# A change to a kernel

A Trainium2 kernel in raw Bass. Each change is traced through the code before it is run; then its result is given, and at the end why.

## The inputs

From the reference program:

~~~python
kernel_name = 'mk_early_fusion_embed_d2_tok_img1024_r4_9e9d65'
~~~

The reference program's inputs, by name, type and shape:

~~~text
x: float32 [32, 3, 128, 128]
x_txt: int32 [32, 128]
L0_tok_W: float32 [768, 256]
L0_tok_b: float32 [256]
L0_txt_weight: float32 [50257, 256]
L0_attn_wq: float32 [256, 256]
L0_attn_wk: float32 [256, 256]
L0_attn_wv: float32 [256, 256]
L0_ffn_w_up: float32 [1024, 256]
L0_ffn_w_down: float32 [256, 1024]
L1_attn_omega: float32 [1, 1, 512]
L1_attn_Win: float32 [1024, 256]
L1_attn_Wl: float32 [512, 512]
L1_attn_bl: float32 [512]
L1_attn_Wv: float32 [512, 512]
L1_attn_bv: float32 [512]
L1_attn_Wout: float32 [256, 512]
L1_ffn_router_indices: int32 [512, 2]
L1_ffn_routing_weights: float32 [512, 8]
L1_ffn_gate_up_proj: float32 [8, 256, 512]
L1_ffn_gate_up_proj_bias: float32 [8, 512]
L1_ffn_down_proj: float32 [8, 256, 256]
L1_ffn_down_proj_bias: float32 [8, 256]
~~~

## The kernel

This version passes the check below. Parts that the changes do not touch are left out, as marked.

~~~python
from contextlib import ExitStack
import concourse.bass as bass
from concourse import mybir
ALU = mybir.AluOpType
ACT = mybir.ActivationFunctionType
F32 = mybir.dt.float32
F32R = mybir.dt.float32r
I32 = mybir.dt.int32
U32 = mybir.dt.uint32
AX_X = mybir.AxisListType.X
P = 128
NB = 32
D = 256
DC = D // P
N_IMG = 64
# ... lines 16 to 21 left out
G = NB // 2
# ... lines 23 to 29 left out
MASKED = -3.0e38
E_N = 8
MT = 512
# ... lines 33 to 43 left out
def part_a(nc, W, io, consts):
    with ExitStack() as ctx:
# ... lines 46 to 74 left out
        stats2, moments2 = sb("ln2_stats", [P, TILES, 6]), sb("ln2_moments", [P, TILES, 2])
        pair, roots = sb("ln2_pair", [P, 2, TILES]), sb("ln2_roots", [P, 2, TILES])
        den2, scale2 = sb("ln2_den", [P, TILES]), sb("ln2_scale", [P, TILES])
        xn2 = sb("x2_normed", [P, TILES, D])
        x2_h, x2_l = sb("x2T_hi", [P, DC, GT], F32R), sb("x2T_lo", [P, DC, GT], F32R)
        act = sb("gelu_out", [P, DEEP, GT])
        sq = sb("gelu_sq", [P, DEEP, GT])
        warm, warm_gelu = sb("exp_table_warm", [P, 1]), sb("gelu_table_warm", [P, 1])
        sqsum = sb("gelu_sq_sum", [P, GT])
        act_h, act_l = sb("gelu_hi", [P, FC, GT], F32R), sb("gelu_lo", [P, FC, GT], F32R)
        flat_act = act[:].rearrange("p a b -> p (a b)")
        wq, wk = (flat_act[:, i * DC * D:(i + 1) * DC * D].rearrange("p (a b) -> p a b", a=DC) for i in range(2))
        tern_tmp = sq[:].rearrange("p a b -> p (a b)")[:, 0:1024]
        vec, soft = sb("channel_vectors", [P, 3, IC]), sb("softplus", [P, 7, IC])
        ms, rms = sb("rms_mean", [P, TILES]), sb("rms_root", [P, TILES])
        rden, rscale = sb("rms_den", [P, TILES]), sb("rms_scale", [P, TILES])
        ps = W.ps
        XT = ps[:, 0:2, :]
        SC = ps[:, 2:4, :].rearrange("p a b -> p (a b)")
        VO = ps[:, 4:6, :].rearrange("p a b -> p (a b)")
        MERGED = ps[:, 4, :].rearrange("p (a b) -> p a b", a=DC)
        ident, ones, halfpow = consts.ident, consts.ones, consts.halfpow
        s = {}
        for name in """tern_in0 tern_in1 stage_in0 stage_in1 stage_in2 ids_in0 ids_in1 w_hi w_lo w_abs_parts w_abs w_alpha w_alpha_ps w_sum w_sign const_in mask_zero mask_ready
                merge_ps qk_in qk_ready
                patch_in patch_hi patch_lo tok_done emb_img text_in0 text_in1 ln_stats ln_aggr ln_ve ln_rstd ln_out xT_done
                x_hi x_lo t_done t_hi t_lo v_done v_hi v_lo score_done max_done negmax_done exp_done pT_done pT_hi
                pT_lo pv_done rinv_done h1_done ln2_stats ln2_aggr ln2_pair ln2_roots ln2_den ln2_scale ln2_out
                x2T_done x2_hi x2_lo up_done gelu_done sq_done ffn_hi ffn_hi_s ffn_lo ffn_lo_v sqsum_done ss_done ms_done rms_done
                warmed gelu_warmed rden_done rscale_done down_done h2_done stored
                vec_in c1 c2 c3 c4 c5 c6 c7 c8 rows_out raw_in nat_ps nat_ready""".split():
            s[name] = sem("A_" + name)
        def flat(t):
            return t[:].rearrange("p a b -> p (a b)")
        chunks = []
        for src, hi, lo in ((io["tokW"], tok_h, tok_l), (io["wvT"], wv_h, wv_l)):
            cols = flat(hi).shape[1]
            for a in range(0, cols, 1024):
                b = min(cols, a + 1024)
                chunks.append((src[:, a:b], flat(hi)[:, a:b], flat(lo)[:, a:b], b - a))
        tern = [(io["upT"], 0, flat(up_w)), (io["downT"], 1, flat(dn_w))]
        block = ctx.enter_context(nc.Block())
        order = """ids_load exp gelu_table tok merge pT up.0 up.1 patch_split patch_load emb pT_split root1 gelu.0 gelu.1 v
                v_split apply1 qk_split abs_down up.2 up.3 gelu.2 add.1 up.4 pv gelu.3 add.2 xT gelu.4 up.5 x_split tern_up.0
                gelu.5 up.6 add.3 up.7 gelu.6 gelu.7 exp_table t h1 root2 gather t_split tern_up.1 tern_down.0 tern_down.1 add.4 add.5
                down.0 down.1 score scale2 add.6 add.7 x2T down.2 max ss x2_split rscale
                h2.0 h2.1 h2.2""".split()
        order = [(w.split(".")[0], int((w + ".0").split(".")[1])) for w in order]
        offset = {"turn_win": 0, "fold": 0, "up": 0, "gelu": 0, "add": 0, "down": 0, "ss": 0, "rscale": 0, "h2": 0, "tok": 2, "emb": 2, "root1": 2, "apply1": 2,
                  "xT": 2, "x_split": 2, "t": 2, "t_split": 2, "score": 2, "max": 2, "abs_down": 1, "tern_up": 2, "tern_down": 1, "merge": 2, "qk_split": 2, "patch_load": 4, "ids_load": 3,
                  "patch_split": 3, "gather": 3}
# ... lines 126 to 132 stand in the diff
            order_last.insert(at, ("fold", m))
        def run(eng, piece, prepare=None):
            def step(g, sl, half, order=order):
                if prepare is not None and isinstance(g, int):
                    prepare(g)
                for kind, k in order:
                    off = offset.get(kind, 1)
                    if not isinstance(g, int) or 0 <= g + off < G:
                        piece(kind, k, g + off, (sl + off) % 2, half + (sl + off) // 2)
            for g in (-4, -3, -2, -1, 0, 1):
                step(g, g % 2, g // 2)
            with eng.Fori(1, G // 2 - 2) as half_:
                step(2 * half_, 0, half_)
                step(2 * half_ + 1, 1, half_)
            for g in range(G - 4, G):
                step(g, g % 2, g // 2, order_last if g == G - 1 else order)
        chunks_of = {-3: (0, 1)}
        def existing(n):
            return min(n + 1, G) if isinstance(n, int) else n + 1
        lo_vector = ()
        hi_scalar = (5, 6, 7)
        lo_pool = [k for k in range(FC) if k not in lo_vector]
        last_lo_vector = (1, 3, 5, 7)
        def wait_lo(eng, n, k):
            if k < 0:
                n, k = n - 1, k + FC
            if isinstance(n, int) and n < 0:
                return
            if isinstance(n, int) and n == G - 1:
                if k in last_lo_vector:
                    eng.wait_ge(s["ffn_lo_v"], last_lo_vector.index(k) + 1)
                else:
                    eng.wait_ge(s["ffn_lo"], FC * n + k // 2 + 1)
            elif k in lo_vector:
                eng.wait_ge(s["ffn_lo_v"], len(lo_vector) * n + lo_vector.index(k) + 1)
            else:
                eng.wait_ge(s["ffn_lo"], len(lo_pool) * n + lo_pool.index(k) + 1)
        stage_in = [s["stage_in0"], s["stage_in1"], s["stage_in2"]]
        text_in = [s["text_in0"], s["text_in1"]]
        ids_in = [s["ids_in0"], s["ids_in1"]]
        stage_at = (0, 1024, 1536)
        raw_tern = [W.raw_l[:].rearrange("p a b -> p (a b)"), W.raw_v[:].rearrange("p a b -> p (a b)")]
        tern_in = [s["tern_in0"], s["tern_in1"]]
        @block.sync
        def _(sp):
            def prepare(g):
                if g == -4:
                    sp.dma_start(ids[:, 0, :], io["ids"][0]).then_inc(ids_in[0], 16)
                if g == G - 4:
                    sp.dma_start(vec[:], io["vectors"]).then_inc(s["vec_in"], 16)
                if g == G - 1:
# ... lines 184 to 186 left out
                if g == G - 4:
# ... lines 188 to 219 left out
            sp.wait_ge(s["stored"], 64 * G)
        @block.gpsimd
        def _(pool):
            nc.gpsimd.memset(mask[:], 0.0).then_inc(s["mask_zero"], 1)
            pool.wait_ge(s["mask_zero"], 1)
            nc.gpsimd.affine_select(out=mask[:, 0, :], in_=mask[:, 0, :], compare_op=ALU.is_ge, fill=MASKED,
                                    base=0, pattern=[[-1, D]], channel_multiplier=1).then_inc(s["mask_zero"], 1)
            pool.wait_ge(s["mask_zero"], 2)
            nc.gpsimd.affine_select(out=mask[:, 0, 0:N_IMG], in_=mask[:, 0, 0:N_IMG], compare_op=ALU.is_ge,
                                    fill=MASKED, base=N_IMG - 1, pattern=[[0, N_IMG]],
                                    channel_multiplier=-1).then_inc(s["mask_zero"], 1)
            nc.gpsimd.memset(mask[:, 1, N_IMG:2 * N_IMG], MASKED)
            nc.gpsimd.memset(mask[:, 2, 0:N_IMG], MASKED)
            nc.gpsimd.affine_select(out=mask[:, 1:3, P:2 * P], in_=mask[:, 1:3, P:2 * P], compare_op=ALU.is_ge,
                                    fill=MASKED, base=0, pattern=[[0, 2], [-1, P]],
                                    channel_multiplier=1).then_inc(s["mask_ready"], 1)
# ... lines 236 to 251 left out
            def piece(kind, k, n, sl, half):
                if kind == "gather" and not (isinstance(n, int) and n == 0):
                    gather(n, sl, half)
                if kind == "gelu" and k in lo_pool and not (isinstance(n, int) and n == G - 1 and k in last_lo_vector):
# ... lines 256 to 287 left out
        def _(sc):
# ... lines 289 to 309 left out
            def piece(kind, k, n, sl, half):
# ... lines 311 to 329 left out
                if kind == "turn_win":
# ... lines 331 to 334 left out
                if kind == "exp_table" and isinstance(n, int) and n == G - 1:
                    sc.wait_ge(s["c1"], 1)
                    nc.scalar.activation(soft[:, 1, :], soft[:, 0, :], ACT.Exp, scale=-1.0).then_inc(s["c2"], 1)
                    sc.wait_ge(s["c3"], 1)
                    nc.scalar.activation(soft[:, 3, :], soft[:, 2, :], ACT.Ln).then_inc(s["c4"], 1)
                    wait(sc, s["gelu_warmed"], G)
                    nc.scalar.activation(warm_gelu[:], ones[:, 0:1], ACT.Gelu)
                elif kind == "exp_table":
                    wait(sc, s["warmed"], n)
                    nc.scalar.activation(warm[:], ones[:, 0:1], ACT.Exp).then_inc(s["warmed"], 1)
                if kind == "gelu_table":
                    wait(sc, s["gelu_warmed"], n)
                    nc.scalar.activation(warm_gelu[:], ones[:, 0:1], ACT.Gelu).then_inc(s["gelu_warmed"], 1)
                if kind == "exp":
                    sc.wait_ge(s["negmax_done"], n + 1)
                    wait(sc, s["rinv_done"], n)
                    for i in range(TILES):
                        last = nc.scalar.activation(prob[:, i, :], prob[:, i, :], ACT.Exp, bias=negmax[:, i:i + 1],
# ... lines 353 to 370 left out
        def _(v):
# ... lines 372 to 421 left out
            def prepare(g):
                if g == G - 2:
                    softplus_arg()
                if g == G - 1:
# ... lines 426 to 445 left out
            def piece(kind, k, n, sl, half):
# ... lines 447 to 452 left out
                if kind == "gelu" and isinstance(n, int) and n == G - 1 and k in last_lo_vector:
# ... lines 454 to 460 left out
                if kind == "add" and isinstance(n, int) and n == G - 1:
# ... lines 462 to 478 left out
                if kind == "x2_split":
                    lo(x2_l[:], XT[:, :, 0:GT], x2_h[:].bitcast(F32), s["x2_hi"], s["x2_lo"], n)
# ... lines 481 to 557 left out
                if kind == "scale2":
                    if isinstance(n, int) and n == G - 1:
# ... lines 560 to 580 left out
        def _(pe):
            def product(out, terms):
                for n, (a, b) in enumerate(terms):
# ... lines 584 to 596 left out
            fill = {("tok", 0): 40, ("xT", 0): 16, ("t", 0): 10, ("score", 0): 10, ("pv", 0): 10, ("xT", 1): 4,
                    ("t", 1): 10, ("score", 1): 10}
            def piece(kind, k, n, sl, half):
                if isinstance(n, int):
                    for _ in range(fill.get((kind, n), 0)):
# ... lines 602 to 609 left out
                if kind in ("x_split", "tern_down") and isinstance(n, int) and n == 0 and k == 0:
                    q = ("x_split", "tern_down").index(kind)
                    pe.wait_ge(s["w_abs"], q + 1)
                    nc.tensor.matmul(ps[:, 7, q:q + 1], ones[:], absum[:, q:q + 1], start=True,
                                     stop=True).then_inc(s["w_alpha_ps"], 1)
                if kind == "up":
                    if k < 2:
                        wait(pe, s["h2_done"], TILES * n - 1 + k)
                        pe.wait_ge(s["x2_lo"], n + 1)
                        if isinstance(n, int) and n == 0 and k == 0:
                            pe.wait_ge(s["w_sum"], 2)
                    else:
                        pe.wait_ge(s["gelu_done"], FC * n + k - 1)
                    w = up_w[:]
                    product(ps[:, 6 + k % 2, 0:GT],
                            [(w[:, kk, k * P:(k + 1) * P], x[:, kk, :]) for kk in range(DC) for x in (x2_h, x2_l)]
                            ).then_inc(s["up_done"], 1)
                if kind == "down":
                    if k < 2:
                        pe.wait_ge(s["gelu_done"], FC * n + 7)
                    else:
                        pe.wait_ge(s["gelu_done"], FC * n + FC)
                    for c in range(FC):
                        if k == 0:
                            if c == 0 and isinstance(n, int) and n == 0:
                                pe.wait_ge(s["w_sum"], 4)
                            wait_lo(pe, n, c)
                        for x in (act_h, act_l):
                            last = nc.tensor.matmul(ps[:, 6 + k // 2, (k % 2) * D:(k % 2 + 1) * D],
                                                    x[:, c, k * P:(k + 1) * P], dn_w[:, c, :],
                                                    start=(c == 0 and x is act_h), stop=(c == FC - 1 and x is act_l))
                    if k > 0:
                        last.then_inc(s["down_done"], 1)
                if kind == "ss":
                    pe.wait_ge(s["sqsum_done"], (FC - 1) * (n + 1))
                    pe.wait_ge(s["h1_done"], existing(n + 1))
                    for i in range(TILES):
                        last = nc.tensor.matmul(ps[:, 5, D + i:D + i + 1], sqsum[:, i * P:(i + 1) * P], ones[:, 0:1],
                                                start=True, stop=True)
                    last.then_inc(s["ss_done"], 1)
                if kind == "tok":
                    pe.wait_ge(s["patch_lo"], n + 1)
                    wait(pe, s["max_done"], n)
                    if isinstance(n, int) and n == 0:
                        pe.wait_ge(s["w_lo"], 2)
                    product(ps[:, 2, 0:D], three(lambda c: pat_h[:, c, :], lambda c: pat_l[:, c, :],
                                                 lambda c: tok_h[:, c, :], lambda c: tok_l[:, c, :],
                                                 range(KPC))).then_inc(s["tok_done"], 1)
                if kind == "turn_win":
                    pe.wait_ge(s["raw_in"], 48)
                    pe.wait_ge(s["h1_done"], G)
                    for m in range(IC):
                        for c in range(DC):
                            last = nc.tensor.transpose(ps[:, (4, 2)[m // 2], (m % 2) * D + c * P:(m % 2) * D + (c + 1) * P],
                                                       W.raw_in[:, c, m * P:(m + 1) * P], ident[:])
                        if m % 2:
                            last.then_inc(s["nat_ps"], 1)
                if kind == "fold":
                    pe.wait_ge(s["nat_ready"], 2)
                    group, m = k // IC, k % IC
                    nc.tensor.matmul(ps[:, group, :], W.nat[:, m, group * P:(group + 1) * P], W.raw_l[:, m, :],
                                     start=(m == 0), stop=(m == IC - 1))
                if kind == "xT":
                    pe.wait_ge(s["ln_out"], n + 1)
                    wait(pe, s["pT_lo"], n)
                    turn(xn, s["xT_done"])
                if kind == "t":
                    pe.wait_ge(s["x_lo"], n + 1)
                    pe.wait_ge(s["emb_img"], n + 1)
                    if isinstance(n, int) and n == 0:
                        pe.wait_ge(s["qk_ready"], 2)
                    for mm in range(DC):
                        last = product(ps[:, 2 + mm, 0:GT],
                                       three(lambda c: qk_h[:, c, mm * P:(mm + 1) * P],
                                             lambda c: qk_l[:, c, mm * P:(mm + 1) * P],
                                             lambda c: xT_h[:, c, :], lambda c: xT_l[:, c, :], range(DC)))
                    last.then_inc(s["t_done"], 1)
                if kind == "v":
                    pe.wait_ge(s["x_lo"], n + 1)
                    wait(pe, s["h1_done"], n)
                    wait(pe, s["ms_done"], n - 1)
                    if isinstance(n, int) and n == 0:
                        pe.wait_ge(s["w_lo"], 3)
                    for i in range(TILES):
                        last = product(VO[:, i * D:(i + 1) * D],
                                       three(lambda c: xT_h[:, c, i * P:(i + 1) * P],
                                             lambda c: xT_l[:, c, i * P:(i + 1) * P],
                                             lambda c: wv_h[:, c, :], lambda c: wv_l[:, c, :], range(DC)))
                    last.then_inc(s["v_done"], 1)
                if kind == "score":
                    pe.wait_ge(s["t_lo"], n + 1)
                    for i in range(TILES):
                        last = product(SC[:, i * D:(i + 1) * D],
                                       three(lambda c: tT_h[:, c, i * P:(i + 1) * P],
                                             lambda c: tT_l[:, c, i * P:(i + 1) * P],
                                             lambda c: keys(xT_h, c, i), lambda c: keys(xT_l, c, i), range(DC)))
                    last.then_inc(s["score_done"], 1)
                if kind == "pT":
                    pe.wait_ge(s["exp_done"], n + 1)
                    wait(pe, s["x2_lo"], n)
                    pairs = ((0, 0), (1, 0), (1, 1), (2, 0), (2, 1))
                    for j, (i, part) in enumerate(pairs):
                        last = nc.tensor.transpose(ps[:, j // 4, (j % 4) * P:(j % 4 + 1) * P],
                                                   prob[:, i, part * P:(part + 1) * P], ident[:])
                    last.then_inc(s["pT_done"], 1)
                if kind == "pv":
                    pe.wait_ge(s["pT_lo"], n + 1)
                    pe.wait_ge(s["v_lo"], n + 1)
                    terms = (((0, 0),), ((1, 0), (2, 1)), ((3, 0), (4, 2)))
                    for i in range(TILES):
                        last = product(VO[:, i * D:(i + 1) * D],
                                       [t for blk, kt in terms[i] for t in (
                                           (pT_h[:, blk, :], v_h[:, kt, :]), (pT_h[:, blk, :], v_l[:, kt, :]),
                                           (pT_l[:, blk, :], v_h[:, kt, :]))])
# ... lines 724 to 729 left out
def part_b(nc, W, E, io, consts):
# ... lines 731 to 733 left out
    with ExitStack() as ctx:
        def sb(name, shape, dt=F32):
            return ctx.enter_context(nc.sbuf_tensor(name, shape, dt))
        ident, ones, halfpow = consts.ident, consts.ones, consts.halfpow
# ... lines 738 to 744 left out
        warm = sb("B_table_warm", [P, 1])
        minus = sb("B_minus_same_batch", [P, P])
# ... lines 747 to 777 left out
        for name in """rows_in wout_in m_ps m_hi m_lo w_hi w_lo minus_zero first_ready first_sum h_zero bias_l bias_v
# ... lines 779 to 816 left out
        def _(sp):
# ... lines 818 to 820 left out
            for j in range(2):
                load(j)
            sp.dma_start(rows[:].rearrange("p k c -> p (k c)"),
                         W.rows.to_broadcast([P, 3 * DI])).then_inc(s["rows_in"], 16)
            sp.dma_start(raw_out[:].rearrange("p a b -> p (a b)"), io["WoutT"]).then_inc(s["wout_in"], 16)
            for j in range(2, 4):
                load(j)
            for sem_ in E.s.values():
                sp.sem_clear(sem_)
            for i in range(FIRST, LAST):
                if i == TT - 18:
                    for a, b in ((E.b_up, io["up_bias"]), (E.b_dn, io["down_bias"])):
                        sp.dma_start(a[:], b).then_inc(E.s["const_in"], 16)
                    for a, b in ((E.picked, io["picked"]), (E.weights, io["routing"])):
                        for q, lo, hi, q_in, lo_in in ((0, 0, P, 0, 0), (2, 0, P, 3, 0), (1, 0, 64, 1, 64), (1, 64, P, 2, 0),
                                                       (3, 0, 64, 1, 0), (3, 64, P, 2, 64)):
                            sp.dma_start(a[lo:hi, q, :], b[lo_in:lo_in + hi - lo, q_in, :]).then_inc(E.s["const_in"], 16)
                    sp.wait_ge(s["w_lo"], 3)
                    sp.wait_ge(s["m_ps"], 2)
                    for e in range(2):
                        sp.dma_start(E.raw[e], io["experts"][e]).then_inc(E.s["raw_in%d" % e], 16)
                if i + 9 in range(TT, TT + 3):
                    q = i + 9 - TT
                    for j in range(28, 32):
                        wait_stored(sp, j)
                    sp.dma_start(E.acc[:, q, :], io["out"][q, 0:P, :]).then_inc(res_in[(TT + q) % 8], 16)
                if i == TT + 1:
                    for j in range(TT - 5, TT - 1):
                        wait_stored(sp, j)
                    for b in range(2):
                        sp.dma_start(E.acc[b * (P // 2):b * (P // 2) + 60, 3, :],
                                     io["out"][b, P:T - 4, :]).then_inc(E.s["h_in"], 16)
                if has(i - 2):
                    j = i - 2
                    wait_stored(sp, j - 4)
                    sp.wait_ge(s["res"], j + 1)
                    if j == TT - 1:
                        for b in range(2):
                            sp.dma_start(E.acc[b * (P // 2) + 60:(b + 1) * (P // 2), 3, :],
                                         res[4 * b:4 * b + 4, j % R_RES, :]).then_inc(E.s["h_in"], 16)
                    sp.dma_start(io["out"][:, 4 * j:4 * j + 4, :], res[:, j % R_RES, :]).then_inc(stored[j % 4], 16)
                if has(i + 9):
                    load(i + 9)
                if has(i + 2):
                    j = i + 2
                    wait(sp, s["y"], j - R_RING + 1)
                    sp.wait_ge(s["u"], j + 1)
                    sp.wait_ge(s["drive"], j + 1)
                    sp.wait_ge(s["gate"], j + 1)
                    for g in range(IC):
                        sp.dma_start(ring[g * NB:(g + 1) * NB, j % R_RING].rearrange("b r w c -> b (r w c)"),
# ... lines 872 to 877 stand in the diff
                pool.wait_ge(s["w_hi"], n + 1)
                nc.gpsimd.tensor_tensor(lo, raw, hi.bitcast(F32), ALU.subtract).then_inc(s["w_lo"], 1)
            for i in range(FIRST, LAST):
                if has(i - 1):
                    j = i - 1
                    pool.wait_ge(s["hs"], j + 1)
                    wait(pool, s["yT"], j - 1)
                    nc.gpsimd.tensor_tensor(y[:, j % 2], ring[:, j % R_RING, :, GATE, :], hs[:, j % 2],
                                            ALU.mult).then_inc(s["y"], 1)
                if has(i + 3):
                    j = i + 3
                    wait(pool, s["u"], j - 1)
                    pool.wait_ge(s["vsq"], j + 1)
                    nc.gpsimd.tensor_tensor(rs[:, j % 2:j % 2 + 1], vv[:, j % 2:j % 2 + 1], halfpow[:, 1, 0:1],
                                            ALU.pow).then_inc(s["rs"], 1)
                if has(i + 1):
                    j = i + 1
                    wait(pool, s["scan"], stepped(4 * (j - 2) + 3) if j >= 2 else 0)
                    wait_arrived(pool, j)
                    nc.gpsimd.tensor_tensor(lu[:, j % 2], ring[:, j % R_RING, :, LAM, :], ring[:, j % R_RING, :, U, :],
                                            ALU.mult).then_inc(s["lu"], 1)
                if has_x(i + 5):
                    j = i + 5
                    pool.wait_ge(s["aggr"], j + 1)
                    nc.gpsimd.tensor_scalar(ve[:], moments[:, 1:2], LN_EPS, None, ALU.add)
                    nc.gpsimd.tensor_scalar(nmean[:], moments[:, 0:1], -1.0, None, ALU.mult).then_inc(s["ve"], 1)
                    wait(pool, s["applied"], j - 1)
                    pool.wait_ge(s["ve"], j + 1)
                    nc.gpsimd.tensor_tensor(rstd[:, j % 2:j % 2 + 1], ve[:], halfpow[:, 1, 0:1],
                                            ALU.pow).then_inc(s["rstd"], 1)
                    pool.wait_ge(s["rstd"], j + 1)
                    nc.gpsimd.tensor_tensor(shift[:, j % 2:j % 2 + 1], nmean[:], rstd[:, j % 2:j % 2 + 1],
                                            ALU.mult).then_inc(s["shift"], 1)
                if i == TT - 10:
                    pool.wait_ge(E.s["w_hi"], 1)
                    nc.gpsimd.tensor_tensor(E.w_l[:], E.raw[0], E.w_h[:].bitcast(F32), ALU.subtract).then_inc(E.s["w_lo"], 1)
# ... lines 914 to 929 stand in the diff
                nc.scalar.activation((l_h, v_h)[n // 2][:, n % 2, :], ps[:, MERGE[n], :], ACT.Copy).then_inc(s["m_hi"], 1)
            merged(0)
# ... lines 932 to 937 stand in the diff
            for i in range(FIRST, LAST):
                if has(i + 2):
                    j = i + 2
                    sc.wait_ge(s["z"], j + 1)
                    wait(sc, s["gate"], j)
                    nc.scalar.activation(th_z[:], ps[:, bank("z", j), :], ACT.Tanh, scale=0.5).then_inc(s["tanh_z"], 1)
                if has(i + 3):
                    j = i + 3
                    wait(sc, s["drive"], j)
                    if j == 0:
                        sc.wait_ge(s["m_lo"], 2)
                    nc.scalar.activation(ps[:, bank("v", j), :], v_row, ACT.Copy).then_inc(s["bias_v"], 1)
                if has(i - 1):
                    j = i - 1
                    sc.wait_ge(s["scan"], decayed(4 * j + 4) if j + 1 < TT else stepped(4 * j + 3))
                    wait(sc, s["y"], j - 1)
                    nc.scalar.activation(hs[:, j % 2].rearrange("p a b -> p (a b)"), ps[:, STATE + j % 2, :],
                                         ACT.Copy).then_inc(s["hs"], 1)
                if has(i + 3):
                    j = i + 3
                    sc.wait_ge(s["l"], j + 1)
                    nc.scalar.activation(ps[:, bank("l", j), :], ps[:, bank("l", j), :], ACT.Tanh,
                                         scale=0.5).then_inc(s["tanh_l"], 1)
                if i == TT - 12:
                    sc.wait_ge(E.s["raw_in0"], 16)
                    nc.scalar.activation(E.w_h[:], E.raw[0], ACT.Copy).then_inc(E.s["w_hi"], 1)
                if has_x(i + 4):
                    j = i + 4
                    wait(sc, s["xT"], j - 1)
                    sc.wait_ge(s["shift"], j + 1)
                    nc.scalar.activation(xn[:, j % 2, :], row_tile(j), ACT.Identity,
                                         scale=rstd[:, j % 2:j % 2 + 1],
                                         bias=shift[:, j % 2:j % 2 + 1]).then_inc(s["applied"], 1)
                if has(i + 3):
                    j = i + 3
                    sc.wait_ge(s["v"], j + 1)
                    wait(sc, s["rs"], j - 1)
                    nc.scalar.activation(junk[:], ps[:, bank("v", j), :], ACT.Square, scale=SQRT_HALF,
                                         accum_out=vv[:, j % 2:j % 2 + 1]).then_inc(s["vsq"], 1)
                if has(i - 1):
                    j = i - 1
                    wait(sc, s["wout"], j - 1)
                    sc.wait_ge(s["yT"], j + 1)
                    nc.scalar.activation(y_h[:, j % 2].rearrange("p a b -> p (a b)"), ps[:, TURN, :],
                                         ACT.Copy).then_inc(s["y_hi"], 1)
                if has_x(i + 4):
                    j = i + 4
                    wait(sc, s["z"], min(j - 1, TT))
                    sc.wait_ge(s["xT"], j + 1)
                    nc.scalar.activation(x_tiles(j)[0], XT, ACT.Copy).then_inc(s["x_hi"], 1)
# ... lines 988 to 996 stand in the diff
                    j = i + 3
                    wait_arrived(sc, j - 2)
                    sc.wait_ge(s["rs"], j + 1)
                    nc.scalar.activation(stage[:, j % 2, U, :], ps[:, bank("v", j), :], ACT.Copy,
                                         scale=rs[:, j % 2:j % 2 + 1]).then_inc(s["u"], 1)
                    sc.wait_ge(s["log_decay"], j + 1)
                    nc.scalar.activation(stage[:, j % 2, LAM, :], u2[:], ACT.Exp).then_inc(s["lam"], 1)
                    if has(j + 1):
                        prefill_l(j + 1)
        @block.vector
        def _(v):
            nc.vector.tensor_reduce(first[:], ident[:, 0:P:4], AX_X, ALU.add).then_inc(s["first_sum"], 1)
            v.wait_ge(s["first_sum"], 1)
            nc.vector.tensor_scalar(first[:], first[:], -1.0, 1.0, ALU.mult, ALU.add).then_inc(s["first_ready"], 1)
            nc.vector.memset(state(-1, 3), 0.0).then_inc(s["h_zero"], 1)
            v.wait_ge(s["h_zero"], 1)
            def merged(n):
                hi, lo = ((l_h, l_l), (v_h, v_l))[n // 2]
                v.wait_ge(s["m_hi"], n + 1)
                nc.vector.tensor_tensor(lo[:, n % 2, :], ps[:, MERGE[n], :], hi[:, n % 2, :].bitcast(F32),
                                        ALU.subtract).then_inc(s["m_lo"], 1)
            merged(0)
            merged(1)
            def ahead(t):
                j, k = t // 4, t % 4
                if k == 0:
                    wait_arrived(v, j)
                    wait(v, s["hs"], j - 1)
                wait(v, s["scan"], stepped(t - 1) if t else 0)
                nc.vector.tensor_tensor_reduce(prod[:], ring[:, j % R_RING, k, U, :], previous(j, k), 1.0, 0.0, ALU.mult,
                                               ALU.add, part[:, t % 2:t % 2 + 1]).then_inc(s["scan"], 1)
                nc.vector.tensor_tensor(state(j, k), ring[:, j % R_RING, k, LAM, :], previous(j, k),
                                        ALU.mult).then_inc(s["scan"], 1)
                v.wait_ge(s["scan"], decayed(t))
                nc.vector.tensor_tensor(state(j, k), state(j, k), ring[:, j % R_RING, k, DRIVE, :],
                                        ALU.subtract).then_inc(s["scan"], 1)
            def step(i, k):
                if not has(i):
                    return
                t = 4 * i + k
                if k == 0:
                    v.wait_ge(s["lu"], i + 1)
                v.wait_ge(s["scan"], driven(t))
                v.wait_ge(s["dot"], t + 1)
                nc.vector.scalar_tensor_tensor(out=state(i, k), in0=lu[:, i % 2, k, :], scalar=dot[:, t % 2:t % 2 + 1],
                                               in1=state(i, k), op0=ALU.mult, op1=ALU.add).then_inc(s["scan"], 1)
                if t + 1 < T:
                    ahead(t + 1)
            for i in range(FIRST, LAST):
                if i == 0:
                    ahead(0)
                step(i, 0)
                if has(i - 2):
                    j = i - 2
                    v.wait_ge(s["wout"], j + 1)
                    nc.vector.scalar_tensor_tensor(out=res[:, j % R_RES, :], in0=ps[:, OUT, 0:D], scalar=0.5,
                                                   in1=res[:, j % R_RES, :], op0=ALU.mult,
                                                   op1=ALU.add).then_inc(s["res"], 1)
                if has(i + 2):
                    j = i + 2
                    v.wait_ge(s["tanh_z"], j + 1)
                    nc.vector.scalar_tensor_tensor(out=stage[:, j % 2, GATE, :], in0=th_z[:], scalar=1.0,
                                                   in1=ps[:, bank("z", j), :], op0=ALU.add,
                                                   op1=ALU.mult).then_inc(s["gate"], 1)
                step(i, 1)
                if has(i + 3):
                    j = i + 3
                    if j == 0:
                        v.wait_ge(s["rows_in"], 16)
                    v.wait_ge(s["tanh_l"], j + 1)
                    wait(v, s["lam"], j)
                    nc.vector.scalar_tensor_tensor(out=u2[:], in0=ps[:, bank("l", j), :], scalar=1.0, in1=sp_row,
                                                   op0=ALU.add, op1=ALU.mult).then_inc(s["log_decay"], 1)
                if has_x(i + 5):
                    j = i + 5
                    wait(v, s["aggr"], j)
                    wait_res_in(v, j)
                    nc.vector.bn_stats(stats[:], row_tile(j)).then_inc(s["stats"], 1)
# ... lines 1075 to 1080 stand in the diff
                    v.wait_ge(s["y_hi"], j + 1)
                    nc.vector.tensor_tensor(y_l[:, j % 2].rearrange("p a b -> p (a b)"), ps[:, TURN, :],
                                            y_h[:, j % 2].rearrange("p a b -> p (a b)").bitcast(F32),
                                            ALU.subtract).then_inc(s["y_lo"], 1)
                if has_x(i + 4):
                    j = i + 4
                    hi_, lo_ = x_tiles(j)
# ... lines 1088 to 1095 stand in the diff
                    v.wait_ge(s["lam"], j + 1)
                    if j == 0:
                        nc.vector.tensor_scalar(stage[:, 0, LAM, :], stage[:, 0, LAM, :], first[:], None,
                                                ALU.mult).then_inc(s["first_ready"], 1)
                        v.wait_ge(s["first_ready"], 2)
                    v.wait_ge(s["xi"], j + 1)
                    nc.vector.scalar_tensor_tensor(out=stage[:, j % 2, DRIVE, :], in0=stage[:, j % 2, LAM, :], scalar=1.0,
                                                   in1=ps[:, bank("xi", j), :], op0=ALU.subtract,
                                                   op1=ALU.mult).then_inc(s["drive"], 1)
        @block.tensor
        def _(pe):
            def merge(n):
                for m in range(IC):
                    last = nc.tensor.matmul(ps[:, MERGE[n], :], nat[:, m, (n % 2) * P:(n % 2 + 1) * P], W.raw_v[:, m, :],
                                            start=(m == 0), stop=(m == IC - 1))
                last.then_inc(s["m_ps"], 1)
            merge(2)
            merge(3)
            def project(out, j, hi, lo, biased=False, ks=range(DC)):
                terms = [t for c in ks for t in ((x_h[:, j % 2, c, :], hi[:, c, :]), (x_h[:, j % 2, c, :], lo[:, c, :]),
                                                 (x_l[:, j % 2, c, :], hi[:, c, :]))]
                for n, (a, b) in enumerate(terms):
                    last = nc.tensor.matmul(out, a, b, start=(not biased and ks[0] == 0 and n == 0),
                                            stop=(ks[-1] == DC - 1 and n == len(terms) - 1),
                                            skip_group_check=biased)
                return last
            def step(i, k):
                if not has(i):
                    return
                t = 4 * i + k
                if t == 0:
                    pe.wait_ge(s["minus_zero"], 8)
                pe.wait_ge(s["scan"], products(t))
                nc.tensor.matmul(dot[:, t % 2:t % 2 + 1], minus[:], part[:, t % 2:t % 2 + 1], start=True,
                                 stop=True).then_inc(s["dot"], 1)
                if i >= TT - 3:
                    pe.wait_ge(s["u"], TT)
                    for _ in range(6):
                        nc.tensor.transpose(ps[:, bank("v", TT - 1), 0:P], ident[:], ident[:])
            def wout(j, first, stop):
                terms = [t for g in range(IC) for t in ((y_h[:, j % 2, g, :], out_h[:, g, :]),
                                                        (y_h[:, j % 2, g, :], out_l[:, g, :]),
                                                        (y_l[:, j % 2, g, :], out_h[:, g, :]))]
                for n in range(first, stop):
                    last = nc.tensor.matmul(ps[:, OUT, 0:D], *terms[n], start=(n == 0), stop=(n == len(terms) - 1))
                if stop == len(terms):
                    last.then_inc(s["wout"], 1)
            parted = (TT - 4, TT - 3)
            for i in range(FIRST, LAST):
                step(i, 0)
                if i - 2 in parted:
                    wout(i - 2, 3, 3 * IC)
# ... lines 1148 to 1197 left out
def part_c(nc, E, io, consts):
    MQ = MT // P
    SLOTS = 4
    with ExitStack() as ctx:
# ... lines 1202 to 1217 left out
        gate, up, si, glu = (sb("C_" + x, [P, 2, MT]) for x in ("gate", "up", "silu", "glu"))
# ... lines 1219 to 1261 left out
        def _(sc):
            def split(e):
                sc.wait_ge(raw_in[e % 2], 16 * (e // 2 + 1))
                if e >= SLOTS:
                    sc.wait_ge(s["down"], MQ * (e - SLOTS + 1))
# ... lines 1267 to 1274 left out
            for e in range(E_N):
# ... lines 1276 to 1281 left out
                if e >= 2:
                    sc.wait_ge(s["down"], MQ * (e - 1))
# ... lines 1284 to 1287 left out
        def _(v):
# ... lines 1289 to 1311 left out
            def combine(e):
                for q in range(MQ):
                    v.wait_ge(s["down"], MQ * e + q + 1)
# ... lines 1315 to 1318 left out
            for e in range(E_N):
# ... lines 1320 to 1327 left out
                for m in range(2):
# ... lines 1329 to 1331 left out
                    nc.vector.tensor_scalar(up[:, m, :], ps[:, 4 + m, :], b_up_one[:, e, m:m + 1], 1.0 - LIMIT, ALU.add,
                                            ALU.max).then_inc(s["up_b"], 1)
                for m in range(2):
# ... lines 1335 to 1338 left out
                    nc.vector.scalar_tensor_tensor(out=glu[:, m, :], in0=up[:, m, :], scalar=1.0 + LIMIT, in1=si[:, m, :],
# ... lines 1340 to 1351 left out
        def _(pe):
            def product(out, lh, ll, rh, rl):
                terms = [t for k in range(DC) for t in ((lh(k), rh(k)), (lh(k), rl(k)), (ll(k), rh(k)))]
                for i, (a, b) in enumerate(terms):
# ... lines 1356 to 1367 left out
            def down(e):
                pe.wait_ge(s["a_lo"], e + 1)
                for q in range(MQ):
# ... lines 1371 to 1374 left out
                    product(ps[:, (6, 7, 0, 1)[q], 0:D], lambda k: a_h[:, e % 2, k, q * P:(q + 1) * P],
                            lambda k: a_l[:, e % 2, k, q * P:(q + 1) * P],
                            lambda k: w_h[e % SLOTS][:, 4 * D + k * D:4 * D + (k + 1) * D],
                            lambda k: w_l[e % SLOTS][:, 4 * D + k * D:4 * D + (k + 1) * D]).then_inc(s["down"], 1)
# ... lines 1379 to 1388 left out
            for e in range(E_N):
# ... lines 1390 to 1396 left out
                if e >= 2:
                    down(e - 2)
            down(E_N - 2)
            down(E_N - 1)
def program(nc, io):
    with ExitStack() as ctx:
# ... lines 1403 to 1405 left out
        consts.ident, consts.ones = sb("ident", [P, P]), sb("ones", [P, P])
# ... lines 1407 to 1412 left out
        made = ctx.enter_context(nc.semaphore("consts_made"))
        with nc.Block() as block:
            @block.gpsimd
            def _(pool):
                nc.gpsimd.memset(consts.ident[:], 0.0).then_inc(zeroed, 1)
                nc.gpsimd.memset(consts.ones[:], 1.0)
# ... lines 1419 to 1421 left out
                nc.gpsimd.affine_select(out=consts.ident[:], in_=consts.ident[:], compare_op=ALU.not_equal, fill=1.0,
                                        base=0, pattern=[[-1, P]], channel_multiplier=1).then_inc(made, 1)
                pool.wait_ge(made, 1)
        both = ctx.enter_context(ExitStack())
        W.ps = both.enter_context(nc.psum_tensor("psAB", [P, 8, 512], F32))
# ... lines 1427 to 1429 left out
        E.names = """h_in const_in raw_in0 raw_in1 stats aggr ve rstd shift normed xT x_hi x_lo cast eq eq_sum wc wc_scaled wcT
                wcT_copy bias bias_added w_hi w_lo gu b_up_one gate_b up_b silu act a_hi a_lo down acc stored""".split()
# ... lines 1432 to 1441 left out
def kernel(x, x_txt, L0_tok_W, L0_tok_b, L0_txt_weight, L0_attn_wq, L0_attn_wk, L0_attn_wv, L0_ffn_w_up,
# ... lines 1443 to 1453 left out
    pat = x.reshape(G, 2, 3, 8, 16, 8, 16).transpose(0, 2, 4, 6, 1, 3, 5).reshape(G, KPC, P, P).transpose(0, 2, 1, 3)
# ... lines 1455 to 1462 left out
    arrays = {
        "patches": pat, "ids": np.asarray(x_txt).reshape(G, 2, P).transpose(0, 2, 1),
# ... lines 1465 to 1487 left out
~~~

## The check

Each version is built for the chip and then run in the instruction-level simulator with its race detector on. The run must end, and the outputs must be finite and agree with the reference within bounds. A version can fail by a data race, a semaphore race, a deadlock, NaN or inf, wrong values, a read of memory that it has not written, or a refusal by the build. The simulator fills memory that was never written with NaN and refuses most reads of bytes that still belong to an earlier tile.

## Change 1, to the kernel above

~~~diff
--- before.py
+++ after.py
@@ -126,7 +126,7 @@
         order_last = [w for w in order if w[0] != "ss"]
         order_last.insert(order_last.index(("add", 7)) + 1, ("ss", 0))
         order_last.insert(0, ("turn_win", 0))
-        for m, behind in enumerate((("up", 2), ("up", 4), ("up", 6), ("down", 2), ("down", 2), ("down", 2), ("down", 2), ("down", 2))):
+        for m, behind in enumerate((("turn_win", 0), ("up", 4), ("down", 2), ("down", 2), ("down", 2), ("down", 2), ("down", 2), ("down", 2))):
             at = order_last.index(behind) + 1
             while order_last[at][0] == "fold":
                 at += 1
@@ -872,6 +872,11 @@
                                      stage[:, j % 2, :, g * P:(g + 1) * P]).then_inc(arrived[j % 4], 16)
         @block.gpsimd
         def _(pool):
+            nc.gpsimd.memset(minus[:], 0.0).then_inc(s["minus_zero"], 1)
+            for n, apart in enumerate(range(-96, 97, 32)):
+                pool.wait_ge(s["minus_zero"], n + 1)
+                nc.gpsimd.affine_select(out=minus[:], in_=minus[:], compare_op=ALU.not_equal, fill=-1.0, base=apart,
+                                        pattern=[[-1, P]], channel_multiplier=1).then_inc(s["minus_zero"], 1)
             def weight_lo(n):
                 lo, hi, raw = ((in_l[:, 0], in_h[:, 0], W.raw_in[:, 0]), (in_l[:, 1], in_h[:, 1], W.raw_in[:, 1]),
                                (out_l[:], out_h[:], raw_out[:]))[n]
@@ -914,16 +919,11 @@
                 if i == -5:
                     weight_lo(0)
                     weight_lo(1)
-                if i == -4:
+                if i == -2:
                     weight_lo(2)
-                    nc.gpsimd.memset(minus[:], 0.0).then_inc(s["minus_zero"], 1)
-                    for n, apart in enumerate(range(-96, 97, 32)):
-                        pool.wait_ge(s["minus_zero"], n + 1)
-                        nc.gpsimd.affine_select(out=minus[:], in_=minus[:], compare_op=ALU.not_equal, fill=-1.0, base=apart,
-                                                pattern=[[-1, P]], channel_multiplier=1).then_inc(s["minus_zero"], 1)
         @block.scalar
         def _(sc):
-            nc.scalar.activation(warm[:], ones[:, 0:1], ACT.Tanh)
+            nc.scalar.activation(warm[:], ones[:, 0:1], ACT.Exp)
             def merged(n):
                 if n >= 2:
                     sc.wait_ge(s["m_ps"], n - 1)
@@ -932,6 +932,7 @@
             merged(1)
             for c in range(DC):
                 nc.scalar.activation(in_h[:, c], W.raw_in[:, c], ACT.Copy).then_inc(s["w_hi"], 1)
+            merged(2)
             def prefill_l(j):
                 wait(sc, s["u"], j)
                 nc.scalar.activation(ps[:, bank("l", j), :], l_row, ACT.Copy).then_inc(s["bias_l"], 1)
@@ -988,9 +989,8 @@
                 if i == -4:
                     sc.wait_ge(s["rows_in"], 16)
                     sc.wait_ge(s["m_lo"], 1)
+                    merged(3)
                     prefill_l(0)
-                    merged(2)
-                    merged(3)
                     sc.wait_ge(s["wout_in"], 16)
                     nc.scalar.activation(out_h[:], raw_out[:], ACT.Copy).then_inc(s["w_hi"], 1)
                 if has(i + 3):
@@ -1075,6 +1075,8 @@
                     v.wait_ge(s["stats"], j + 1)
                     wait(v, s["shift"], j)
                     nc.vector.bn_aggr(moments[:], stats[:]).then_inc(s["aggr"], 1)
+                if i == -5:
+                    merged(2)
                 step(i, 2)
                 if has(i - 1):
                     j = i - 1
@@ -1088,8 +1090,7 @@
                     v.wait_ge(s["x_hi"], j + 1)
                     nc.vector.tensor_tensor(lo_, XT, hi_.bitcast(F32), ALU.subtract).then_inc(s["x_lo"], 1)
                 if i == -4:
-                    for n in range(2, 4):
-                        merged(n)
+                    merged(3)
                 step(i, 3)
                 if has(i + 3):
                     j = i + 3
~~~

### Trace

1. The hunks in order.
   - Part A schedule: `fold` 0 moves from behind `("up", 2)` to directly behind `("turn_win", 0)`. `fold` 1 stays behind `up` 4, and `fold` 2 moves from `up` 6 to `down` 2. PE banks 0/1, `W.nat`, `W.raw_l`, `nat_ready`.
   - Part B pool: the `minus` memset and seven selects go to the block's start. `minus_zero`.
   - Pool loop: `weight_lo(2)` moves from i == -4 to -2, and the `minus` code leaves.
   - Scalar: the warm function becomes `Exp`.
   - Scalar: `merged(2)` moves before the loop. `m_ps`, `m_hi`, bank `MERGE[2]`.
   - Scalar at i == -4: `merged(3)` comes before `prefill_l(0)`.
   - Vector: `merged(2)` moves to i == -5, and `merged(3)` stays at -4. `m_lo`.

2. The placement of fold 0. `order_last` starts with `turn_win` at index 0, then `ids_load`, and so on. For m = 0, `at` = 1, so `fold` 0 stands at index 1. At g = G-1, kinds of offset 1 or more fail `0 <= g + off < G`, so only the offset-0 kinds run. PE's list is therefore turn_win, fold 0, up.0, up.1, up.2, ..., where before it was turn_win, up.0, up.1, up.2, fold 0. Several folds behind `down` 2 are kept in increasing order by the `while` line, so the accumulation order is 0, 1, 2, ... with m = 0 first.

3. What fold 0 writes. `group, m = k // IC, k % IC` gives group 0, m 0, so the matmul writes `ps[:, 0, :]`, all of bank 0, with `start=True`. `XT = ps[:, 0:2, :]` shares that bank. Its last user is n = G-1: `x2T` and `x2_split` have offset 1, so they run at g = G-2. There the vector engine runs `lo(x2_l[:], XT[:, :, 0:GT], x2_h..., s["x2_hi"], s["x2_lo"], n)`, reading banks 0 and 1 and bringing `x2_lo` to G.

4. Question: what makes PE wait for that vector read before fold 0? In the old order, `up` k = 0 ran `pe.wait_ge(s["x2_lo"], n + 1)`, which is x2_lo >= G, before fold 0. In the new order that wait comes after fold 0. PE's remaining waits must cover it.
   - `turn_win` waits `raw_in` >= 48, a DMA count, and `h1_done` >= G. The `h1` kind precedes `x2T` and `x2_split` in the order, and x2 is made from h1, so h1_done says nothing about the later vector read.
   - At g = G-2, PE items after `x2T` are `down` 2, waiting on `gelu_done`, and `ss`, waiting on `sqsum_done` >= (FC-1)(G-1) and on `h1_done`. Neither is `x2_lo` at G.
   - `pT` waits `x2_lo` only for the earlier n, at least one back.

5. The last candidate is `pe.wait_ge(s["nat_ready"], 2)`. The printed lines show a `turn_win` branch on the scalar engine, whose body is left out, and none on the vector engine. The vector engine's first six piece lines are left out. With IC = 4, PE raises `nat_ps` at m = 1 and m = 3, two halves, matching the count of 2. If both copies are scalar's, nat_ready = 2 carries scalar's own progress: its copies come after its x2_h write for G-1 (x2_hi). The vector subtraction starts only after x2_hi, and scalar is not shown waiting for its end. An x2_hi increment precedes the vector read, so scalar's progress does not include it.

6. The interleaving: scalar finishes x2_h for G-1; vector begins the subtraction from banks 0/1, or is still held by earlier work. PE, already through `ss`, transposes into banks 4 and 2; scalar copies both halves; nat_ready reaches 2; PE writes bank 0. No printed edge places the vector read before this write. The Trainium skill (PSUM page) says that a TensorE write and a VectorE read on one bank and quadrant at once are a collision, and that PSUM must be guarded by semaphore. Timing often puts the subtraction first, but timing is not an order.

7. Fold 0's other operands: `W.raw_l` is covered by raw_in >= 48 in turn_win, and `W.nat` by nat_ready. For a cycle: scalar's turn_win is first in its own list and needs only PE's transposes, which precede fold 0, on the printed lines. Fold 1 and later come after up.0's x2_lo wait. Fold 4, the first into bank 1, is also behind it. No further hazard there.

8. Part B `minus`. Memset gives `minus_zero` 1; the select with n = 0 waits 1, and the select with n = 6 waits 7 and makes 8. PE waits `minus_zero` >= 8 at t == 0, and each select waits for its predecessor. The Trainium skill (GPSIMD page) warns that consecutive Pool instructions are no barrier between cores; here a wait stands between each pair. `minus` is part B's own tensor, so the earlier start meets no shown part B user.

9. `weight_lo(2)` waits `w_hi` >= 3. Increments are two for in_h, then out_h at scalar i = -4. Pool at i = -2 reaches the wait later, with w_lo still ordered 1, 2, 3. Nothing printed needs w_lo 3 before y(0) at i = 1. SP's wait for it is at TT-18. This closes unless a hidden PE consumer sits before, and a late pool would only delay it.

10. Merges. Scalar `merged(2)` waits m_ps >= 1; PE's `merge(2)` is its first work, with no wait, so there is no cycle. m_hi counts 0, 1, 2 become 1, 2, 3 before the loop, and `merged(3)` waits m_ps 2 and makes 4. Vector `merged(2)` at i = -5 waits m_hi 3, and `merged(3)` waits 4. m_lo reaches 3 then 4 in the same numerical order. Scalar's v prefill at i = -3 wants m_lo 2, made before vector's loop.

11. `prefill_l(0)` follows m_lo >= 1 as before, now also after scalar's own merged(3). The moved merges only read their banks earlier. The `MERGE` and `bank` tables are left out, but no write moves ahead of a shown reader. The `Exp` warm-up reads `ones` and changes only a table load.

12. Weighing: part B's moves close on their counts. The forecast fault is in part A: PE's fold 0 into bank 0 has lost the `x2_lo` >= G wait that preceded it, while the vector engine's last `x2_split` still reads bank 0. The doubt is whether a left-out line, such as a vector share of the `nat_ready` copies or a scalar wait, carries that order. On the printed lines nothing does, so a data race is expected.

Verdict before the run: it fails with a data race (chance of passing: 30 in 100).

### Result

The version failed with a data race.

~~~text
PsumBankConflict: PSUM bank conflict (core 0): PE WRITE(psAB) and the earlier DVE READ(psAB) both use PSUM bank 0, partitions 0-31, and nothing orders them: the earlier instruction is DVE instruction #893 and engine PE is only synchronized with DVE instructions through #891.
Prior Instruction I-2432 : DVE TensorTensor wait:S[A_x2_hi]>=16 out=[dt.float32r@x2T_lo_set:[[768, 128], [1, 768]]] in=[dt.float32@psAB_set:[[4096, 128], [512, 2], [1, 384]], dt.float32@x2T_hi_set:[[768, 128], [1, 768]]] op=AluOpType.subtract  update:S[A_x2_lo]++1
Current Instruction I-4363 :  PE Matmult wait:S[A_nat_ready]>=2 out=[dt.float32@psAB_set:[[4096, 128], [1, 512]]] in=[dt.float32@raw_Wl_set:[[2048, 128], [1, 512]], dt.float32@Win_rows_set:[[1024, 128], [1, 128]]] start_tensor_calc=True stop_tensor_calc=False tile_size=(128, 128) tile_position=(0, 0) 
~~~

## Trying a fix

Step 5 of the trace found this fault: `nat_ready` >= 2 carries no order for the vector subtraction. The message confirms it: the PE Matmult is fold 0 writing bank 0, the DVE TensorTensor is the last `x2_split` (`A_x2_hi` >= 16), and PE has followed DVE only through #891, not #893. A wait for `x2_lo` >= G must precede fold 0.

~~~diff
--- before.py
+++ after.py
@@ -666,4 +666,5 @@
                             last.then_inc(s["nat_ps"], 1)
                 if kind == "fold":
+                    pe.wait_ge(s["x2_lo"], G)
                     pe.wait_ge(s["nat_ready"], 2)
                     group, m = k // IC, k % IC
~~~

The reported subtraction itself raises `x2_lo` to G, so the wait orders it, and the scalar read behind `x2_hi`, before fold 0. The next PE piece, `up` 0, already needs the same count, and the vector engine reaches it with work from g = G-2, so no cycle is expected. Later folds repeat a satisfied wait. The remaining risk is a hidden fault in part B, whose bank tables are left out; its printed counts close. Chance of passing: 88 in 100.

The patched version passed the check.

The run confirms that PE's wait for `x2_lo` >= G orders the last `x2_split` before fold 0; the patched version was not run on a chip. The patch cures the fault and keeps every moved line. It gives up only fold 0's freedom to start before that subtraction ends. The same wait stands before the later folds too, where `up` 0 already supplies it. Part B's hunks passed together; no run tested one alone.

## Why change 1 failed

The deciding rule, that accesses of two engines to one PSUM bank and quadrant must be ordered, stands in the Trainium skill's PSUM page. Before the change `fold` 0 stood behind `("up", 2)`, so the wait in `up` 0 of the last step protected bank 0. On a chip the unordered pair could collide or overwrite the bank before it is read, damaging `x2_l`; whether the timing ever meets was not tested.

The trace in hindsight. The forecast was right, by the real cause. Steps 3 to 5 decided it. Step 4 holds as written: neither `down` 2 nor `ss` waits on `x2_lo`, and the waits on it at g = G-2, in `up` (n + 1, with n = G-2) and `pT` (n, with n = G-1), reach only G-1 = 15. Step 5 assumed IC = 4 and scalar-only `nat_ready` copies from left-out lines; the message settles whether those copies carried the order: they did not. Step 7 also leaned on IC = 4. Steps 9 to 11 rested partly on left-out PE lines and bank tables; the patched version keeps those part B moves and passes.

To carry over. When a PE write to a PSUM bank is moved earlier in its queue, list the waits it used to stand behind and check that the ones left still cover the earlier reads and writes of that bank, in the same quadrants, by every other engine.
